# A change to a kernel

A Trainium2 kernel in raw Bass. Each change is traced through the code before it is run; then its result is given, and at the end why.

## The inputs

From the reference program:

~~~python
kernel_name = 'mk_xattn_ffn_d4_seqx_r8_9103e9'
~~~

The reference program's inputs, by name, type and shape:

~~~text
x: float32 [64, 64, 256]
ctx_2048: float32 [64, 64, 256]
mask_BxSxS2_ff0: float32 [64, 64, 64]
mask_BxS2_bk0: bool [64, 64]
L0_xattn_wq: float32 [256, 256]
L0_xattn_bq: float32 [256]
L0_xattn_wk: float32 [256, 256]
L0_xattn_bk: float32 [256]
L0_xattn_wv: float32 [256, 256]
L0_xattn_bv: float32 [256]
L0_xattn_wo: float32 [256, 256]
L0_xattn_bo: float32 [256]
L0_ffn_Wq: float32 [256, 512]
L0_ffn_keys: float32 [4, 128, 2, 64]
L0_ffn_e_down: float32 [2048, 256]
L0_ffn_e_up: float32 [2048, 256]
L1_xattn_Wq: float32 [256, 256]
L1_xattn_Wg: float32 [256, 256]
L1_xattn_bg: float32 [256]
L1_xattn_Wkv: float32 [512, 256]
L1_xattn_Wo: float32 [256, 256]
L1_ffn_w_up_q: int32 [1024, 256]
L1_ffn_w_up_scale: float32 [1024, 4]
L1_ffn_b_up: float32 [1024]
L1_ffn_w_up_lora_a: float32 [256, 16]
L1_ffn_w_up_lora_b: float32 [16, 1024]
L1_ffn_w_down_q: int32 [256, 1024]
L1_ffn_w_down_scale: float32 [256, 16]
L1_ffn_b_down: float32 [256]
L1_ffn_w_down_lora_a: float32 [1024, 16]
L1_ffn_w_down_lora_b: float32 [16, 256]
L2_ffn_ln1_w: float32 [256]
L2_ffn_ln2_w: float32 [256]
L2_ffn_wq: float32 [256, 2048]
L2_ffn_wk: float32 [256, 2048]
L2_ffn_wv: float32 [256, 2048]
L2_ffn_wo: float32 [2048, 256]
L2_ffn_gate_w: float32 [16, 256]
L2_ffn_eg_w: float32 [16, 176, 256]
L2_ffn_eu_w: float32 [16, 176, 256]
L2_ffn_ed_w: float32 [16, 256, 176]
L2_ffn_sg_w: float32 [352, 256]
L2_ffn_su_w: float32 [352, 256]
L2_ffn_sd_w: float32 [256, 352]
L3_xattn_norm_w: float32 [256]
L3_xattn_wq: float32 [256, 256]
L3_xattn_wk: float32 [256, 256]
L3_xattn_wv: float32 [256, 256]
L3_xattn_wo: float32 [256, 256]
L3_xattn_wg: float32 [256, 256]
L3_ffn_gate_w: float32 [16, 256]
L3_ffn_wg: float32 [16, 256, 128]
L3_ffn_wu: float32 [16, 256, 128]
L3_ffn_wd: float32 [16, 128, 256]
~~~

## The kernel

This version passes the check below. Parts that the changes do not touch are left out, as marked.

~~~python
import concourse.bass as bass
from concourse import mybir
from contextlib import ExitStack
FP32 = mybir.dt.float32
FP32R = mybir.dt.float32r
BF16 = mybir.dt.bfloat16
U8 = mybir.dt.uint8
U32 = mybir.dt.uint32
I32 = mybir.dt.int32
ALU = mybir.AluOpType
ACT = mybir.ActivationFunctionType
AX = mybir.AxisListType
P = 128
B, S, D = 64, 64, 256
T = B * S
NG = T // P
C = D // P
TILE = 512
# ... lines 19 to 27 left out
        self.sem, self.per_tile, self.k = sem, per_tile, 0
# ... lines 29 to 35 left out
class Core:
    def __init__(self, nc, ctx, args):
        self.nc, self.args = nc, args
        self.x = ctx.enter_context(nc.sbuf_tensor("x", [P, NG * D], FP32))
        self.ident = ctx.enter_context(nc.sbuf_tensor("ident", [P, P], FP32))
        self.identb = ctx.enter_context(nc.sbuf_tensor("identb", [P, P], BF16))
        self.neghalf = ctx.enter_context(nc.sbuf_tensor("neghalf", [P, 16], FP32))
        self.x_in = ctx.enter_context(nc.semaphore("x_in"))
        self.bank = [ctx.enter_context(nc.psum_tensor(f"bank{i}", [P, 512], FP32)) for i in range(8)]
class Stage:
    def __init__(self, core, name):
        self.core, self.nc, self.name = core, core.nc, name
        self.ctx, self.sems = ExitStack(), []
    def sb(self, name, shape, dt=FP32):
        return self.ctx.enter_context(self.nc.sbuf_tensor(f"{self.name}_{name}", shape, dt))
    def passed(self):
        return self.sem("passed")
    def sem(self, name):
        s = self.ctx.enter_context(self.nc.semaphore(f"{self.name}_{name}"))
        self.sems.append(s)
        return s
# ... lines 57 to 84 left out
def dequant_block(core, st, wgs, wds, bup, bdn, NB):
    nc, args, bank = core.nc, core.args, core.bank
    H = NB * P
# ... lines 88 to 101 left out
    parts = [(ua[:, c * P:(c + 1) * P], ub[:, n * 512:(n + 1) * 512], wg[:, c, n * 512:(n + 1) * 512])
             for c in range(C) for n in range(H // 512)]
    parts += [(da[:, n * P:(n + 1) * P], db[:], wd[:, n, :]) for n in range(NB)]
    with nc.Block() as block:
# ... lines 106 to 110 left out
        def _(pe):
            pe.wait_ge(q_in, 16 * len(loads))
            for n, (rows, cols, target) in enumerate(parts):
# ... lines 114 to 116 left out
                nc.tensor.matmul(bank[n % 4][:, 0:width], rows, cols, start=True, stop=True).then_inc(lora, 1)
        @block.vector
        def _(dve):
# ... lines 120 to 128 left out
            for n, (w, parts_) in enumerate(((wg, wgs), (wd, wds))):
                dve.wait_ge(hi_made, n + 1)
                nc.vector.tensor_tensor(out=parts_[1][:], in0=w[:], in1=parts_[0][:], op=ALU.subtract)
        @block.scalar
        def _(act):
            act.wait_ge(added, len(parts))
            nc.scalar.activation(wgs[0][:], wg[:], ACT.Copy).then_inc(hi_made, 1)
            nc.scalar.activation(wds[0][:], wd[:], ACT.Copy).then_inc(hi_made, 1)
    tmp.close()
def ffn_stage(core, name, kind, front_kind, blocks, top_k=0, first=0, store=False):
    nc, args, bank, x = core.nc, core.args, core.bank, core.x
    st = Stage(core, name)
    sb, sem = st.sb, st.sem
    NB = blocks
    H = NB * P
    E = 16
    gated, peer, relu = kind == "gated", kind == "peer", kind == "relu"
    ln = front_kind == "ln"
    split = gated or relu
    if split:
        wgs = [sb(n, [P, C, H], FP32R) for n in ("wg_hi", "wg_lo")]
        wus = [sb(n, [P, C, H], FP32R) for n in ("wu_hi", "wu_lo")] if gated else None
        wds = [sb(n, [P, NB, D], FP32R) for n in ("wd_hi", "wd_lo")]
        hTs = [sb(n, [P, 2, C, TILE], FP32R) for n in ("hT_hi", "hT_lo")]
        hhs = [sb(n, [P, 2, TILE], FP32R) for n in ("hh_hi", "hh_lo")]
        PARTS = ((0, 0), (0, 1), (1, 0))
        hi_ready, lo_ready, hT_hi_ready = sem("hi_ready"), sem("lo_ready"), sem("hT_hi_ready")
    else:
        wg = sb("wg", [P, C, H])
        wd = sb("wd", [P, NB, D])
        hT = sb("hT", [P, C, TILE])
    hTf2 = [sb(f"hTf{n}", [P, C, TILE]) for n in range(2 if peer else 1)]
    hh = sb("hh", [P, 2, TILE])
    a = sb("a", [P, 2, TILE])
    b = sb("b", [P, 2, TILE]) if gated else None
    G, U, CW, Y, F = bank[0:2], bank[2:4], bank[4], bank[5:7], bank[7]
    RING = [U[0], U[1], F] if peer else [F]
# ... lines 166 to 170 left out
    y_used, hT_ready, hTf_ready = sem("y_used"), sem("hT_ready"), sem("hTf_ready")
    f_filled, f_emptied = sem("f_filled"), sem("f_emptied")
    if ln:
        xn = sb("xn", [P, GT, D])
        stats, mv = sb("stats", [P, GT, 6]), sb("mv", [P, GT, 2])
        ve, rstd = sb("ve", [P, GT]), sb("rstd", [P, GT])
        var_ready, rstd_ready, xn_ready = sem("var_ready"), sem("rstd_ready"), sem("xn_ready")
        ln_chain = Chain(sem("ln_chain"), 2)
    else:
# ... lines 180 to 190 stand in the diff
        bup, bdn = sb("bup", [P, NB]), sb("bdn", [P, D])
        y_sum = sem("y_sum")
        NF = NTR
        dequant_block(core, st, wgs, wds, bup, bdn, NB)
    if peer:
        NH = 4
        wq, bdk, qTs = sb("wq", [P, C, NH * P]), sb("bdk", [P, NH, 256]), sb("qTs", [P, NH, TILE])
# ... lines 198 to 201 left out
        sums, wtab = sb("sums", [P, 2, H]), sb("wtab", [P, H])
        cwT_all = sb("cwT_all", [P, 2, NB, TILE])
        sum_ready, sum_used = sem("sum_ready"), sem("sum_used")
        w_ready, cwT_ready, bdk_zero = sem("w_ready"), sem("cwT_ready"), sem("bdk_zero")
        peer_chain = Chain(sem("peer_chain"), GT * (7 + 1 + 6))
        NS, NW = 2, H // 512
        NF = GT * (NS + NW)
        assert NF % R == 0
    if peer:
        IN_RING, in_filled, in_emptied, NIN = [CW], sem("in_filled"), sem("in_emptied"), NTR + NH
    else:
        IN_RING, in_filled, in_emptied, NIN = RING, f_filled, f_emptied, NF
    def is_last_tile(t):
        return isinstance(t, int) and t == NT - 1
# ... lines 216 to 218 left out
    def norm_dve(dve, t):
# ... lines 220 to 233 left out
        for g in range(GT):
            i = nc.vector.tensor_scalar(xn[:, g, :], group_x(t, g), mv[:, g, 0:1], rstd[:, g:g + 1],
                                        ALU.subtract, ALU.mult)
# ... lines 237 to 247 left out
    def front_bank(pe, t, k):
        if some(t * NF + k + 1 - R):
            pe.wait_ge(f_emptied, t * NF + k + 1 - R)
# ... lines 251 to 258 left out
    def transposes_act(act, t, par):
        hTf = hTf2[par if peer else 0]
        if some(t - 1 if peer else t):
            act.wait_ge(hT_ready, t - 1 if peer else t)
        for c in range(C):
# ... lines 264 to 266 left out
            nc.scalar.activation(hTf[:, c, :], IN_RING[c % len(IN_RING)][:], ACT.Copy).then_inc(in_emptied, 1)
    def loaded_act(act, t, par):
        act.wait_ge(hTf_in, (t + 1) * 16)
        nc.scalar.activation(hTs[0][:, par, :, :], hTf[:], ACT.Copy).then_inc(hT_hi_ready, 1)
    def load_front_sp(sp, t):
        if some(t):
            sp.wait_ge(hT_ready, t)
        sp.dma_start(hTf[:], args["t_scratch"].rearrange("(c p) n -> p c n", p=P)[:, :, bass.ds(t * TILE, TILE)]).then_inc(hTf_in, 16)
# ... lines 275 to 279 left out
    def logits_pe(pe, t):
        hTf_wait(pe, t)
        F_ = front_bank(pe, t, NTR)
        for g in range(GT):
            for c in range(C):
                i = nc.tensor.matmul(F_[:, g * E:(g + 1) * E], hTf[:, c, g * P:(g + 1) * P], gw[:, c, :],
                                     start=(c == 0), stop=(c == C - 1))
        i.then_inc(f_filled, 1)
    def router_dve(dve, t):
        router_chain.begin(t)
        dve.wait_ge(f_filled, t * NF + NTR + 1)
        logits = F[:, 0:GT * E].rearrange("p (g e) -> p g e", e=E)
        wide = [P, GT, E]
        nc.vector.tensor_reduce(out=rmax[:], in_=logits, axis=AX.X, op=ALU.max).then_inc(router_chain.sem, 1)
        dve.wait_ge(router_chain.sem, router_chain.next())
        nc.vector.tensor_tensor(out=shifted[:], in0=logits, in1=rmax[:].unsqueeze(2).broadcast_to(wide),
                                op=ALU.subtract).then_inc(f_emptied, 1)
        dve.wait_ge(e_ready, t + 1)
        nc.vector.tensor_reduce(out=rsum[:], in_=pr[:], axis=AX.X, op=ALU.add).then_inc(router_chain.sem, 1)
        dve.wait_ge(router_chain.sem, router_chain.next())
        nc.vector.reciprocal(rmax[:], rsum[:]).then_inc(router_chain.sem, 1)
        dve.wait_ge(router_chain.sem, router_chain.next())
        nc.vector.tensor_tensor(out=pr[:], in0=pr[:], in1=rmax[:].unsqueeze(2).broadcast_to(wide), op=ALU.mult).then_inc(router_chain.sem, 1)
        dve.wait_ge(router_chain.sem, router_chain.next())
        dve.sem_inc(passed, 1)
        for g in range(GT):
            i = nc.vector.max(m8[:, g, :], pr[:, g, :])
        i.then_inc(router_chain.sem, 1)
        dve.wait_ge(router_chain.sem, router_chain.next())
        nc.vector.tensor_tensor(out=pm[:], in0=pr[:], in1=m8[:, :, top_k - 1:top_k].broadcast_to(wide), op=ALU.is_ge).then_inc(router_chain.sem, 1)
        dve.wait_ge(router_chain.sem, router_chain.next())
        nc.vector.tensor_tensor(out=pm[:], in0=pm[:], in1=pr[:], op=ALU.mult).then_inc(router_chain.sem, 1)
        dve.wait_ge(router_chain.sem, router_chain.next())
        nc.vector.tensor_reduce(out=rsum[:], in_=pm[:], axis=AX.X, op=ALU.add).then_inc(router_chain.sem, 1)
        dve.wait_ge(router_chain.sem, router_chain.next())
        nc.vector.reciprocal(rmax[:], rsum[:]).then_inc(router_chain.sem, 1)
        dve.wait_ge(router_chain.sem, router_chain.next())
        dve.wait_ge(cw_init, 2)
        if some((t - 1) * NF + NF):
            dve.wait_ge(f_filled, (t - 1) * NF + NF)
        nc.vector.tensor_tensor(out=cw[:, :, 32:32 + E], in0=pm[:], in1=rmax[:].unsqueeze(2).broadcast_to(wide), op=ALU.mult)
        nc.vector.tensor_tensor(out=cw[:, :, 0:E], in0=pm[:], in1=rmax[:].unsqueeze(2).broadcast_to(wide),
                                op=ALU.mult).then_inc(cw_done, 1)
        router_chain.end()
    def router_act(act, t):
        act.wait_ge(f_emptied, t * NF + NTR + 1)
        nc.scalar.activation(pr[:], shifted[:], ACT.Exp).then_inc(e_ready, 1)
    def cwT_pe(pe, t):
        pe.wait_ge(cw_done, t + 1)
        F_ = front_bank(pe, t, NF - 1)
        for g in range(GT):
            i = nc.tensor.transpose(F_[:, g * P:(g + 1) * P], cw[:, g, :], core.ident[:])
        i.then_inc(f_filled, 1)
# ... lines 333 to 340 stand in the diff
        hTf = hTf2[par]
        hTf_wait(pe, t)
        for h in heads:
            F_ = input_bank(pe, t, NTR + h)
            for c in range(C):
                i = nc.tensor.matmul(F_[:], wq[:, c, h * P:(h + 1) * P], hTf[:, c, :], start=(c == 0), stop=(c == C - 1))
            i.then_inc(in_filled, 1)
    def queries_act(act, t, heads):
        for h in heads:
            act.wait_ge(in_filled, t * NIN + NTR + h + 1)
            nc.scalar.activation(qTs[:, h, :], CW[:], ACT.Copy).then_inc(in_emptied, 1)
# ... lines 352 to 364 left out
    def scores_act(act, t, g):
# ... lines 366 to 369 left out
        for n in range(NS):
            k = first_of_group(g) + n
            act.wait_ge(f_filled, t * NF + k + 1)
            nc.scalar.activation(sims[:, g % 2, 2 * n:2 * n + 2, :], RING[k % R][:].rearrange("p (h k) -> p h k", h=2),
                                 ACT.Copy).then_inc(f_emptied, 1)
    def pick_dve(dve, t, g):
        dve.wait_ge(f_emptied, t * NF + first_of_group(g) + NS)
# ... lines 377 to 407 left out
    def sum_pool(pool, t, g, h):
        n = (t * GT + g) * NH + h
        pool.wait_ge(f_emptied, t * NF + first_of_group(g) + NS)
# ... lines 411 to 415 left out
    def table_dve(dve, t, g, h):
        n = (t * GT + g) * NH + h
        dve.wait_ge(sum_ready, n + 1)
        if h == 0:
            if some(t * NF + first_of_table(g - 1) + NW if g else (t - 1) * NF + NF):
                dve.wait_ge(f_filled, t * NF + first_of_table(g - 1) + NW if g else (t - 1) * NF + NF)
# ... lines 422 to 429 left out
        if h == NH - 1:
            nc.vector.tensor_tensor(out=wtab[:, H - 1:H], in0=wtab[:, H - 1:H], in1=rest[:], op=ALU.add).then_inc(w_ready, 1)
# ... lines 432 to 439 left out
    def table_act(act, t, par, g):
        for n in range(NW):
            k = first_of_table(g) + n
            act.wait_ge(f_filled, t * NF + k + 1)
            dst = cwT_all[:, par, 4 * n:4 * n + 4, g * P:(g + 1) * P]
            nc.scalar.activation(dst, RING[k % R][:].rearrange("p (b t) -> p b t", t=P), ACT.Copy).then_inc(f_emptied, 1)
    def same_buffer(j):
        return 1 if NB % 2 and j == 0 else 2
    def projected(out, ws, par, j):
        for n, (pw, ph) in enumerate(PARTS):
# ... lines 450 to 453 left out
    def down_pe(pe, t, j):
# ... lines 455 to 458 left out
        for g in range(GT):
            if split:
                for n, (ph, pw) in enumerate(PARTS):
# ... lines 462 to 465 left out
                i = nc.tensor.matmul(Y[g // 2][:, (g % 2) * D:(g % 2 + 1) * D], hh[:, j % 2, g * P:(g + 1) * P], wd[:, j, :],
                                     start=(j == 0 and g % 2 == 0), stop=(j == NB - 1), skip_group_check=True)
        i.then_inc(hh_used, 1)
    def block_pe(pe, t, par, j, before):
        n = t * NB + j + 1
# ... lines 471 to 478 stand in the diff
            pe.wait_ge(hh_ready if relu else a_ready, n - same_buffer(j))
        if split:
            projected(G[j % 2][:], wgs, par, j).then_inc(g_ready, 1)
        else:
            for c in range(C):
                i = nc.tensor.matmul(G[j % 2][:], wg[:, c, j * P:(j + 1) * P], hT[:, c, :], start=(c == 0), stop=(c == C - 1))
            i.then_inc(g_ready, 1)
        if gated:
            if some(n - same_buffer(j)):
                pe.wait_ge(b_ready, n - same_buffer(j))
# ... lines 489 to 494 stand in the diff
    def block_act(act, t, j):
        n = t * NB + j + 1
        act.wait_ge(g_ready, n)
        if relu:
# ... lines 499 to 504 left out
        else:
            if some(n - same_buffer(j)):
                act.wait_ge(b_ready if gated else hh_ready, n - same_buffer(j))
            nc.scalar.activation(a[:, j % 2, :], G[j % 2][:], ACT.Silu).then_inc(a_ready, 1)
        if gated:
# ... lines 510 to 512 left out
            nc.scalar.activation(hhs[0][:, j % 2, :], hh[:, j % 2, :], ACT.Copy).then_inc(hi_ready, 1)
    def block_pool(pool, t, j):
# ... lines 515 to 519 left out
        nc.gpsimd.tensor_tensor(out=hhs[1][:, j % 2, :], in0=hh[:, j % 2, :], in1=hhs[0][:, j % 2, :],
                                op=ALU.subtract).then_inc(lo_ready, 1)
    def block_dve(dve, t, par, j):
        n = t * NB + j + 1
        if peer and j == NB - 1 and not (isinstance(t, int) and t == NT - 1):
            hand_over_dve(dve, t + 1, 1 - par)
        if gated:
# ... lines 527 to 536 left out
        if peer:
            if j == 0:
                dve.wait_ge(f_emptied, (t + 1) * NF)
# ... lines 540 to 543 left out
    def hand_over_dve(dve, t, par):
        hTf_wait(dve, t)
        if some(t * NB):
            dve.wait_ge(g_ready, t * NB)
        nc.vector.tensor_copy(hT[:], hTf2[par][:]).then_inc(hT_ready, 1)
# ... lines 549 to 560 stand in the diff
        half = GT * D // 2
        for n in range(2):
            xt = x[:, bass.ds(t * (GT * D) + n * half, half)]
            i = nc.vector.tensor_tensor(out=xt, in0=Y[n][:], in1=xt, op=ALU.add)
        if relu:
# ... lines 566 to 570 left out
    NORM, TRANS, LOGITS, ROUTER, WEIGHTS, LOW = 0, 3, 4, 5, 8, 9 if gated else 4
# ... lines 572 to 578 left out
    def front_pe(pe, t, j):
        if ln and not peer and j == TRANS:
            transposes_pe(pe, t)
        if gated and j == LOGITS:
            logits_pe(pe, t)
        if gated and j == WEIGHTS:
            cwT_pe(pe, t)
        if peer and j in SCORES:
            scores_pe(pe, t, SCORES[j])
        if peer and j in TURN:
# ... lines 589 to 596 left out
    def front_act(act, t, par, j):
        if not peer and j == TRANS:
            if ln:
                transposes_act(act, t, par)
            else:
                loaded_act(act, t, par)
        if gated and j == ROUTER:
            router_act(act, t)
        if gated and j == WEIGHTS:
            cwT_act(act, t, par)
        if peer and j in SCORES:
            scores_act(act, t, SCORES[j])
        if peer and j in TURN:
            table_act(act, t, par, TURN[j])
    def pre_act(act, t, par, j):
        if j == PRE_TRANS:
            transposes_act(act, t, par)
        if j in PRE_QUERIES:
            queries_act(act, t, PRE_QUERIES[j])
        if j == PRE_SCORES:
            scores_act(act, t, 0)
    def front_dve(dve, t, par, j):
        if ln and not peer and j == NORM:
            norm_dve(dve, t)
# ... lines 621 to 626 stand in the diff
                peer_chain.begin(t)
            pick_dve(dve, t, PICK[j])
        if peer:
            for g, h in TABLE.get(j, []):
                table_dve(dve, t, g, h)
                if (g, h) == (GT - 1, NH - 1):
                    peer_chain.end()
    def pre_dve(dve, t, par, j):
        if j == PRE_NORM:
            norm_dve(dve, t)
    def front_pool(pool, t, j):
        if ln and not peer and j == NORM:
            norm_pool(pool, t)
        if peer:
# ... lines 641 to 645 left out
    loads = []
    if peer:
        tables_in = sem("tables_in")
        loads = [(wq[:], args["p_wq"].rearrange("(c p) h -> p c h", p=P))]
    QB = 4
# ... lines 651 to 657 stand in the diff
        n0, n1 = quad * QB, min(quad * QB + QB, NB)
        cols, src_cols = slice(n0 * P, n1 * P), slice((first + n0) * P, (first + n1) * P)
        parts = [(args[f"{name[:4]}_{n}"][c * P:(c + 1) * P, src_cols], raws[k * C + c][:, 0:(n1 - n0) * P],
# ... lines 661 to 667 stand in the diff
            if quad:
                if lo is None:
                    sp.wait_ge(w_hi_made, quad * len(raws))
# ... lines 671 to 685 stand in the diff
    with nc.Block() as block:
        @block.sync
        def _(sp):
            for out, in_ in loads:
                sp.dma_start(out, in_).then_inc(weights_in, 16)
            if peer:
# ... lines 692 to 699 left out
            if gated:
# ... lines 701 to 704 left out
            if gated:
                for quad in range(2, QUADS):
                    load_quad_sp(sp, quad)
# ... lines 708 to 716 left out
        n_in = 16 * (len(loads) + (2 if peer else 0))
# ... lines 718 to 724 left out
        def has_pre(t):
            return peer and not (isinstance(t, int) and t >= NT - 2)
        @block.tensor
        def _(pe):
            if n_in:
                pe.wait_ge(weights_in, n_in)
            if peer:
                for j in range(NB):
                    pre_pe(pe, 0, 0, j)
            for j in range(NB):
                front_pe(pe, 0, j)
                if peer:
                    pre_pe(pe, 1, 1, j)
            def tile(t, par):
                for j in range(NB):
                    block_pe(pe, t, par, j, (t, j - 1) if j else None if is_first(t) else (t - 1, NB - 1))
# ... lines 741 to 744 left out
            all_tiles(pe, tile)
            down_pe(pe, NT - 1, NB - 1)
        @block.scalar
        def _(act):
# ... lines 749 to 758 stand in the diff
                        split_act(act, next_quad(t, j))
                    block_act(act, t, j)
                    if not is_last_tile(t):
# ... lines 762 to 779 stand in the diff
                for j in range(NB):
                    if next_quad(t, j):
                        split_dve(dve, next_quad(t, j))
                    early = peer and j == 0
                    if early and not is_last_tile(t):
                        front_dve(dve, t + 1, 1 - par, j)
                    block_dve(dve, t, par, j)
                    if j == 0 and not is_first(t):
                        residual_dve(dve, t - 1)
                    if not early and not is_last_tile(t):
# ... lines 790 to 797 stand in the diff
        def _(pool):
# ... lines 799 to 804 stand in the diff
                    nc.gpsimd.memset(cw[:, :, 32 * n + E:32 * n + E + 1], 1.0).then_inc(cw_init, 1)
            if peer:
                for j in range(NB):
                    pre_pool(pool, 0, j)
            for j in range(NB):
                front_pool(pool, 0, j)
                if peer:
# ... lines 812 to 822 left out
def peer_stage(core):
    nc, args, bank, x = core.nc, core.args, core.bank, core.x
    st = Stage(core, "peer")
    sb, sem = st.sb, st.sem
    PU = 256
    PG = PU // P
    PT = T // PU
    E = 2048
    NB = E // P
# ... lines 832 to 847 left out
    cwT = sb("cwT", [P, 2, NB, PU])
# ... lines 849 to 851 left out
    var_ready, rstd_ready, xn_ready, hT_ready = sem("var_ready"), sem("rstd_ready"), sem("xn_ready"), sem("hT_ready")
# ... lines 853 to 893 left out
    def transposes_pe(pe, t, par):
        pe.wait_ge(xn_ready, t + 1)
        in_free(pe, t, TR)
        F = in_bank(par, TR)
# ... lines 898 to 901 left out
    def transposes_act(act, t, par):
        if some(t):
            act.wait_ge(hT_ready, t)
        in_wait(act, t, TR)
        nc.scalar.activation(hTf[:].rearrange("p c t -> p (c t)"), in_bank(par, TR)[:], ACT.Copy).then_inc(in_emptied, 1)
    def hand_over_dve(dve, t, par):
# ... lines 908 to 910 left out
        nc.vector.tensor_copy(hT[par][:], hTf[:]).then_inc(hT_ready, 1)
    def queries_pe(pe, t, par):
        pe.wait_ge(in_emptied, t * NIN + TR + 1)
        for n in range(2):
            in_free(pe, t, Q0 + n)
            F = in_bank(par, Q0 + n)
# ... lines 917 to 922 left out
    def queries_act(act, t, par):
        for n in range(2):
            in_wait(act, t, Q0 + n)
            nc.scalar.activation(qT[:, 2 * n:2 * n + 2, :].rearrange("p h t -> p (h t)"), in_bank(par, Q0 + n)[:],
                                 ACT.Copy).then_inc(in_emptied, 1)
# ... lines 928 to 937 left out
    def scores_act(act, t, par, g):
# ... lines 939 to 941 left out
        for n in range(2):
            u = S0 + 2 * g + n
            in_wait(act, t, u)
            nc.scalar.activation(sims[:, g, 2 * n:2 * n + 2, :].rearrange("p h k -> p (h k)"), in_bank(par, u)[:],
                                 ACT.Copy).then_inc(in_emptied, 1)
# ... lines 947 to 998 left out
        before = (t * PG + g) * MASKS
# ... lines 1000 to 1023 left out
    def table_act(act, t, par, g, n):
# ... lines 1025 to 1027 left out
        nc.scalar.activation(cwT[:, par, 4 * n:4 * n + 4, g * P:(g + 1) * P], TB[n % 2][:].rearrange("p (b t) -> p b t", t=P),
                             ACT.Copy).then_inc(t_emptied, 1)
    def up_pe(pe, t, par, p):
# ... lines 1031 to 1033 left out
        if p == 0:
            pe.wait_ge(hT_ready, t + 1)
# ... lines 1036 to 1049 left out
    def weigh_dve(dve, t, par, p):
# ... lines 1051 to 1056 left out
        nc.vector.tensor_tensor(out=hh[:, p % 2, :], in0=a[:, p % 2, :],
                                in1=cwT[:, par, 2 * p:2 * p + 2, :].rearrange("p b t -> p (b t)"), op=ALU.mult).then_inc(hh_ready, 1)
# ... lines 1059 to 1186 left out
def self_attention_stage(core):
    nc, args, bank, x = core.nc, core.args, core.bank, core.x
    st = Stage(core, "mha")
    sb, sem = st.sb, st.sem
    NH, HD = 16, 128
    SCALE = float(HD) ** -0.5
    EPS = 1e-6
    QUAD = 4
    wqs, wks, wvs = ([sb(f"{n}_{part}", [P, C, NH * HD], FP32R) for part in ("hi", "lo")] for n in ("wq", "wk", "wv"))
    RAWS = 4
    raw = sb("raw", [P, RAWS, QUAD * HD])
# ... lines 1198 to 1213 left out
    Q, K, V, Y = bank[0], bank[1], bank[2], bank[6:8]
# ... lines 1215 to 1220 left out
    hT_ready = sem("hT_ready")
    q_ready, k_ready, qs_ready, ks_ready = sem("q_ready"), sem("k_ready"), sem("qs_ready"), sem("ks_ready")
    s_ready, s_read, e_ready, p_ready = sem("s_ready"), sem("s_read"), sem("e_ready"), sem("p_ready")
# ... lines 1224 to 1229 left out
    f_filled, f_emptied = sem("f_filled"), sem("f_emptied")
# ... lines 1231 to 1234 left out
    def front_dve(dve, t):
        norm_chain.begin(t)
        for g in range(GT):
            i = nc.vector.bn_stats(stats[:, g, :], group_x(t, g))
        i.then_inc(norm_chain.sem, 1)
        dve.wait_ge(norm_chain.sem, norm_chain.next())
        dve.sem_inc(passed, 1)
        for g in range(GT):
            i = nc.vector.bn_aggr(mv[:, g, :], stats[:, g, :])
        i.then_inc(norm_chain.sem, 1)
        dve.wait_ge(norm_chain.sem, norm_chain.next())
        nc.vector.tensor_scalar(ve[:], mv[:, :, 1], LN_EPS, None, ALU.add).then_inc(var_ready, 1)
        dve.wait_ge(rstd_ready, t + 1)
        nc.vector.tensor_tensor(out=ms[:], in0=rstd[:], in1=rstd[:], op=ALU.mult).then_inc(norm_chain.sem, 1)
        dve.wait_ge(norm_chain.sem, norm_chain.next())
        nc.vector.tensor_tensor(out=ms[:], in0=ms[:], in1=mv[:, :, 1], op=ALU.mult).then_inc(ms_ready, 1)
        dve.wait_ge(r1_ready, t + 1)
        if some((t - 1) * C):
            dve.wait_ge(t_filled, (t - 1) * C)
        for g in range(GT):
            i = nc.vector.tensor_scalar(xr[:, g, :], group_x(t, g), mv[:, g, 0:1], rr[:, g:g + 1], ALU.subtract, ALU.mult)
        i.then_inc(xr_ready, 1)
        norm_chain.end()
# ... lines 1258 to 1267 left out
    def front_pe(pe, t):
# ... lines 1269 to 1271 left out
        for c in range(C):
            if some(t * C + c):
                pe.wait_ge(f_emptied, t * C + c)
# ... lines 1275 to 1277 left out
    def front_act(act, t):
        if some(t - 1):
            act.wait_ge(stored, 16 * (t - 1))
        for c in range(C):
            act.wait_ge(f_filled, t * C + c + 1)
            for pair in range(2):
                half = slice(2 * pair * P, 2 * (pair + 1) * P)
                i = nc.scalar.activation(hTf[:, c, half].rearrange("p (b g k) -> p g b k", b=2, k=S),
                                         V[:, half].rearrange("p (g b k) -> p g b k", b=2, k=S), ACT.Copy, scale=ln1[:, c:c + 1])
            i.then_inc(f_emptied, 1)
    def hand_over_dve(dve, t):
        dve.wait_ge(f_emptied, (t + 1) * C)
# ... lines 1290 to 1295 left out
        nc.vector.tensor_tensor(out=hTs[1][:], in0=hTf[:], in1=hTs[0][:], op=ALU.subtract).then_inc(hT_ready, 1)
# ... lines 1297 to 1301 left out
    NS = len(SPLIT)
    def load_quad_sp(sp, quad):
        cols = slice(quad * QUAD * HD, (quad + 1) * QUAD * HD)
        for n, (w, src, c) in enumerate(SPLIT):
# ... lines 1306 to 1308 left out
            sp.dma_start(raw[:, k % RAWS, :], args[src][c * P:(c + 1) * P, cols]).then_inc(raw_in[k % RAWS], 16)
    def split_act(act, quad):
        cols = slice(quad * QUAD * HD, (quad + 1) * QUAD * HD)
        for n, (w, src, c) in enumerate(SPLIT):
            k = quad * NS + n
            act.wait_ge(raw_in[k % RAWS], 16 * (k // RAWS + 1))
            nc.scalar.activation(w[0][:, c, cols], raw[:, k % RAWS, :], ACT.Copy).then_inc(hi_made, 1)
    def split_dve(dve, quad):
        cols = slice(quad * QUAD * HD, (quad + 1) * QUAD * HD)
        for n, (w, src, c) in enumerate(SPLIT):
            k = quad * NS + n
            dve.wait_ge(hi_made, k + 1)
            nc.vector.tensor_tensor(out=w[1][:, c, cols], in0=raw[:, k % RAWS, :], in1=w[0][:, c, cols], op=ALU.subtract).then_inc(lo_made, 1)
    def next_quad(t, s):
        return s // QUAD + 1 if isinstance(t, int) and t == 0 and s % QUAD == 0 and s < NH - QUAD else None
    def project_pe(pe, t, s):
        total = t * NH + s
        if s == 0:
            pe.wait_ge(hT_ready, t + 1)
# ... lines 1328 to 1341 left out
        if s == FRONT + 1 and not (isinstance(t, int) and t == NT - 1):
            pe.wait_ge(f_emptied, (t + 2) * C)
# ... lines 1344 to 1350 left out
    def project_act(act, t, s):
# ... lines 1352 to 1355 left out
        nc.scalar.activation(qs[:, s % 2, :], Q[:], ACT.Copy).then_inc(qs_ready, 1)
# ... lines 1357 to 1360 left out
        nc.scalar.activation(vs[:, (s // QUAD) % 2, s % QUAD, :], V[:], ACT.Copy).then_inc(v_emptied, 1)
# ... lines 1362 to 1380 left out
    def softmax_dve(dve, t, s):
# ... lines 1382 to 1392 left out
        nc.vector.tensor_tensor(out=p_, in0=p_, in1=smax[:].unsqueeze(2).broadcast_to(wide),
                                op=ALU.subtract).then_inc(shifted, 1)
    def exp_act(act, t, s):
        n, p_ = t * NH + s, pr[:, s % 2, :, :]
        act.wait_ge(shifted, n + 1)
        nc.scalar.activation(p_, p_, ACT.Exp).then_inc(e_ready, 1)
    def normalize_dve(dve, t, s):
        n, wide, p_ = t * NH + s, [P, GT, S], pr[:, s % 2, :, :]
        dve.wait_ge(e_ready, n + 1)
# ... lines 1402 to 1464 left out
    def tail_dve(dve, t):
# ... lines 1466 to 1468 left out
        dve.wait_ge(f_filled, (t + 2) * C if not (isinstance(t, int) and t == NT - 1) else NT * C)
# ... lines 1470 to 1505 left out
    def tail_pe(pe, t):
        pe.wait_ge(tn_ready, t + 1)
        pe.wait_ge(v_emptied, (t + 1) * NH + TAIL + 1 if not (isinstance(t, int) and t == NT - 1) else NT * NH)
# ... lines 1509 to 1514 left out
    def tail_act(act, t):
        if isinstance(t, int) and t == NT - 1:
            act.wait_ge(stored, 16 * t)
        act.wait_ge(hT_ready, t + 2 if not (isinstance(t, int) and t == NT - 1) else NT)
        for c in range(C):
            act.wait_ge(t_filled, t * C + c + 1)
            nc.scalar.activation(tT[:, c, :], V[:], ACT.Copy, scale=ln2[:, c:c + 1]).then_inc(t_emptied, 1)
    def tail_sp(sp, t):
        sp.wait_ge(t_emptied, (t + 1) * C)
        sp.dma_start(args["t_scratch"].rearrange("(c p) n -> p c n", p=P)[:, :, bass.ds(t * TILE, TILE)], tT[:]).then_inc(stored, 16)
# ... lines 1525 to 1632 left out
UNIT = 256
# ... lines 1634 to 1641 left out
def is_first(t):
    return isinstance(t, int) and t == 0
def is_last(t):
    return isinstance(t, int) and t == NU - 1
def quantize_weights_block(core, name, srcs):
    nc, bank = core.nc, core.bank
    st = Stage(core, name)
    sb, sem = st.sb, st.sem
# ... lines 1650 to 1655 left out
    with nc.Block() as block:
        @block.sync
        def _(sp):
            for n, (src, _, _) in enumerate(srcs):
                sp.dma_start(w[:, n * C:(n + 1) * C, :], src.rearrange("(c p) i -> p c i", p=P)).then_inc(w_in, 16)
# ... lines 1661 to 1664 left out
        def _(dve):
# ... lines 1666 to 1677 left out
            nc.vector.tensor_scalar(qw[:], wr[:], MAGIC, None, ALU.subtract).then_inc(chain.sem, 1)
# ... lines 1679 to 1702 left out
def head_attention_stage(core, name, quant):
    nc, args, bank, x = core.nc, core.args, core.bank, core.x
    st = Stage(core, name)
    sb, sem = st.sb, st.sem
    NH, HD, BU = 16, 16, UNIT // S
# ... lines 1708 to 1737 left out
    scored, s_read, m_ready, e_ready = (sem(n) for n in ("scored", "s_read", "m_ready", "e_ready"))
# ... lines 1739 to 1763 left out
    INPUT, KEYS, QUERIES = range(3)
    LAST, V0, V1 = (3, 4, 5) if quant else (5, 3, 4)
    SB = [bank[0:2], bank[2:4]]
    OB = [bank[4], bank[5]]
    FB = [bank[6], bank[7]]
# ... lines 1769 to 1776 left out
    def norm_dve(dve, t):
# ... lines 1778 to 1789 left out
        if quant:
# ... lines 1791 to 1808 left out
            nc.vector.scalar_tensor_tensor(out=qx[:].rearrange("p g d -> p (g d)"), in0=xn[:].rearrange("p g d -> p (g d)"), scalar=MAGIC,
                                           in1=fixed[:, 1:2].broadcast_to([P, GU * D]), op0=ALU.subtract, op1=ALU.add).then_inc(xn_ready, 1)
# ... lines 1811 to 1833 left out
    def keys_pe(pe, t, par):
        pe.wait_ge(ctx_in[par], (t // 2 + 1) * n_ctx)
        F = fbank(pe, t, KEYS)
# ... lines 1837 to 1870 left out
    def input_pe(pe, t):
        pe.wait_ge(xn_ready, t + 1)
        F = fbank(pe, t, INPUT)
        src, idt = (qx, core.identb) if quant else (xn, core.ident)
        F = F[:].bitcast(BF16) if quant else F
# ... lines 1876 to 1881 left out
    def input_act(act, t, par):
        fwait_filled(act, t, INPUT)
        if quant:
            nc.scalar.activation(hT_of(par)[:].rearrange("p c t -> p (c t)"), FB[INPUT % 2][:].bitcast(BF16)[:, 0:C * UNIT],
                                 ACT.Copy).then_inc(emptied[INPUT % 2], 1)
# ... lines 1887 to 1890 left out
    def queries_pe(pe, t, par):
        pe.wait_ge(emptied[INPUT % 2], t * 3 + INPUT // 2 + 1)
        F = fbank(pe, t, QUERIES)
# ... lines 1894 to 1904 left out
    def queries_dve(dve, t):
# ... lines 1906 to 1909 left out
        F = FB[QUERIES % 2]
# ... lines 1911 to 1923 left out
    def values_pe(pe, t, par, n):
        F = fbank(pe, t, (V0, V1)[n])
# ... lines 1926 to 1939 left out
    def transposed_queries_pe(pe, t):
        F = fbank(pe, t, LAST)
# ... lines 1942 to 1946 left out
    def gate_pe(pe, t, par, slot, k):
        F = fbank(pe, slot, k)
# ... lines 1949 to 1980 left out
    def neg_dve(dve, t, par):
# ... lines 1982 to 1984 left out
        nc.vector.tensor_scalar(neg[par][:], kp, 1.0, BIG, ALU.subtract, ALU.mult).then_inc(m_chain.sem, 1)
# ... lines 1986 to 2006 left out
    def exp_act(act, t, g):
# ... lines 2008 to 2011 left out
        i.then_inc(e_ready, 1)
    def transpose_pe(pe, t, g):
        n = t * GU + g
        pe.wait_ge(e_ready, n + 1)
# ... lines 2016 to 2039 left out
    def result_dve(dve, t, par, g):
# ... lines 2041 to 2072 left out
        nc.vector.scalar_tensor_tensor(out=oq[:], in0=o[:], scalar=MAGIC, in1=fixed[:, 1:2].broadcast_to([P, D]),
                                       op0=ALU.subtract, op1=ALU.add).then_inc(on_ready, 1)
    def result_pe(pe, t, g):
        n = t * GU + g
        pe.wait_ge(on_ready, n + 1)
        src, idt = (oq, core.identb) if quant else (o, core.ident)
        F = OB[g][:].bitcast(BF16) if quant else OB[g]
# ... lines 2080 to 2082 left out
    def result_act(act, t, g):
# ... lines 2084 to 2087 left out
        F = OB[g][:].bitcast(BF16) if quant else OB[g]
        nc.scalar.activation(oT[:].rearrange("p c t -> p (c t)"), F[:, 0:C * P], ACT.Copy).then_inc(oT_ready, 1)
# ... lines 2090 to 2098 left out
    def residual_dve(dve, t, par, g):
# ... lines 2100 to 2103 left out
        if not quant:
            dve.wait_ge(emptied[LAST % 2], NU * 3 + 1 if isinstance(t, int) and t == NU - 1 else (t + 2) * 3)
# ... lines 2106 to 2126 left out
    def load_ctx(sp, t, par):
# ... lines 2128 to 2137 left out
        src = args["ctxT"].rearrange("(c p) n -> p c n", p=P)[:, :, bass.ds(t * UNIT, UNIT)]
        sp.dma_start(ctxT[par][:], src).then_inc(ctx_in[par], 16)
# ... lines 2140 to 2284 left out
def linear_attention_stage(core):
    nc, args, bank, x = core.nc, core.args, core.bank, core.x
    st = Stage(core, "lin")
    sb, sem = st.sb, st.sem
# ... lines 2289 to 2314 left out
        sem(n) for n in ("kv_filled", "kv_ready", "o_ready", "on_ready", "oT_filled", "oT_ready", "y_ready", "y_used"))
    norm_chain = Chain(sem("norm_chain"), 2)
    out_chain = Chain(sem("out_chain"), GU * 3)
    KEYS, INPUT, VALUES, QUERIES, GATE = 0, 1, 2, 3, 4
    ORDER = {0: [KEYS, VALUES, GATE], 1: [INPUT, QUERIES]}
    KV = [bank[0], bank[1], bank[2], bank[3]]
    OB = [bank[4], bank[5]]
    FB = [bank[6], bank[7]]
# ... lines 2323 to 2358 left out
    def keys_pe(pe, t, par):
        pe.wait_ge(ctx_in[par], (t // 2 + 1) * 16)
        F = fbank(pe, t, KEYS)
# ... lines 2362 to 2366 left out
    def values_pe(pe, t, par):
        F = fbank(pe, t, VALUES)
# ... lines 2369 to 2380 left out
    def input_pe(pe, t):
        pe.wait_ge(xn_ready, t + 1)
        F = fbank(pe, t, INPUT)
# ... lines 2384 to 2391 left out
    def queries_pe(pe, t):
        emptied_wait(pe, t, INPUT)
        F = fbank(pe, t, QUERIES)
# ... lines 2395 to 2399 left out
    def gate_pe(pe, t):
        F = fbank(pe, t, GATE)
# ... lines 2402 to 2602 left out
def memory_attention_stage(core):
    nc, args, bank, x = core.nc, core.args, core.bank, core.x
    st = Stage(core, "mem")
    sb, sem = st.sb, st.sem
# ... lines 2607 to 2623 left out
    hT_filled, hT_ready, scored, s_read, m_ready, e_ready = (sem(n) for n in ("hT_filled", "hT_ready", "scored", "s_read", "m_ready", "e_ready"))
    p_ready, pT_filled, pT_ready, y_ready, y_used = (sem(n) for n in ("p_ready", "pT_filled", "pT_ready", "y_ready", "y_used"))
    norm_chain, soft_chain = Chain(sem("norm_chain"), 2), Chain(sem("soft_chain"), 3)
    FB, SB, TB, YB = bank[0], bank[1], bank[2], bank[3]
# ... lines 2628 to 2668 left out
        par = t % BUFS
# ... lines 2670 to 2724 left out
        par = t % BUFS
# ... lines 2726 to 2736 left out
        par = t % BUFS
# ... lines 2738 to 2793 left out
def routed_stage(core):
    nc, args, bank, x = core.nc, core.args, core.bank, core.x
    st = Stage(core, "moe3")
    sb, sem = st.sb, st.sem
    E, K = 16, 2
# ... lines 2799 to 2802 left out
    gw, wgu, wd = sb("gw", [P, C, E]), sb("wgu", [P, C, E, 2, P]), sb("wd", [P, E, D])
# ... lines 2804 to 2839 left out
    turned, hTf_ready, logits_ready, shifted, e_ready = (sem(n) for n in ("turned", "hTf_ready", "logits_ready", "shifted", "e_ready"))
# ... lines 2841 to 2847 left out
    b_turned, hT_ready, gu_ready, a_ready, hh_ready, hh_turned, hhT_ready, down_ready, y_ready = (
        sem(n) for n in ("b_turned", "hT_ready", "gu_ready", "a_ready", "hh_ready", "hh_turned", "hhT_ready", "down_ready", "y_ready"))
# ... lines 2850 to 3208 left out
        core = Core(nc, ctx, args)
# ... lines 3210 to 3292 left out
    arrays, args = {}, {}
    for name, v in lay_out(inputs).items():
        arrays[f"in_{name}_dram"] = v
        args[name] = nc.dram_tensor(f"in_{name}_dram", v.shape, mybir.dt.from_np(v.dtype), kind="ExternalInput").ap()
# ... lines 3297 to 3307 left out
~~~

## The check

Each version is built for the chip and then run in the instruction-level simulator with its race detector on. The run must end, and the outputs must be finite and agree with the reference within bounds. A version can fail by a data race, a semaphore race, a deadlock, NaN or inf, wrong values, a read of memory that it has not written, or a refusal by the build. The simulator fills memory that was never written with NaN and refuses most reads of bytes that still belong to an earlier tile.

## Change 1, to the kernel above

~~~diff
--- before.py
+++ after.py
@@ -180,11 +180,12 @@
         hTf_in = sem("hTf_in")
     NTR = C if ln else 0
     if gated:
-        sel, gw = sb("sel", [64, H], FP32R), sb("gw", [P, C, E])
+        sel, gw = sb("sel", [P, H], FP32R), sb("gw", [P, C, E])
         shifted, pr, pm, cw = sb("shifted", [P, GT, E]), sb("pr", [P, GT, E]), sb("pm", [P, GT, E]), sb("cw", [P, GT, P])
         rmax, rsum, m8 = sb("rmax", [P, GT]), sb("rsum", [P, GT]), sb("m8", [P, GT, 8])
-        cwTf, cwT_hi, cwT = sb("cwTf", [64, TILE]), sb("cwT_hi", [64, TILE], FP32R), sb("cwT", [64, 2, TILE], FP32R)
-        e_ready, cw_done, cw_zeroed, cw_init, cwTf_ready = sem("e_ready"), sem("cw_done"), sem("cw_zeroed"), sem("cw_init"), sem("cwTf_ready")
+        cwTf, cwT_hi, cwT = sb("cwTf", [64, TILE]), sb("cwT_hi", [64, TILE], FP32R), sb("cwT", [P, 2, TILE], FP32R)
+        e_ready, cw_done, cw_zeroed, cw_init, cwT_ready = sem("e_ready"), sem("cw_done"), sem("cw_zeroed"), sem("cw_init"), sem("cwT_ready")
+        sel_zeroed = sem("sel_zeroed")
         router_chain = Chain(sem("router_chain"), 9)
         NF = NTR + 2
     if relu:
@@ -333,8 +334,10 @@
     def cwT_act(act, t, par):
         act.wait_ge(f_filled, (t + 1) * NF)
         if some(t):
-            act.wait_ge(hT_ready, t)
+            act.wait_ge(cwT_ready, t)
         nc.scalar.activation(cwT[0:32, par, :], F[0:32, :], ACT.Copy)
+        if isinstance(t, int) and t < 2:
+            nc.scalar.activation(cwT[64:P, par, :], F[64:P, :], ACT.Copy)
         nc.scalar.activation(cwT_hi[32:64, :], F[32:64, :], ACT.Copy)
         nc.scalar.activation(cwTf[32:64, :], F[32:64, :], ACT.Copy).then_inc(f_emptied, 1)
     def queries_pe(pe, t, par, heads):
@@ -471,8 +474,8 @@
         if peer and is_first(t) and j == 0:
             pe.wait_ge(tables_in, 32)
         if gated and is_first(t) and j % QB == 0:
-            pe.wait_ge(w_lo_made, (j // QB + 1) * (len(raws) - 1))
-            pe.wait_ge(w_hi_made, (j // QB + 1) * len(raws))
+            pe.wait_ge(w_lo_made, (j // QB) * (len(raws) - 1) + 2 * C)
+            pe.wait_ge(w_hi_made, (j // QB) * len(raws) + 2 * C)
         if j == 0:
             pe.wait_ge(hT_ready, t + 1)
         if some(n - same_buffer(j)):
@@ -489,6 +492,11 @@
             projected(U[j % 2][:], wus, par, j).then_inc(u_ready, 1)
             if some(n - 1):
                 pe.wait_ge(hh_ready, n - 1)
+            if j == 0:
+                pe.wait_ge(cwT_ready, t + 1)
+            if is_first(t) and j % QB == 0:
+                pe.wait_ge(w_lo_made, (j // QB + 1) * (len(raws) - 1))
+                pe.wait_ge(w_hi_made, (j // QB + 1) * len(raws))
             nc.tensor.matmul(CW[:], sel[:, j * P:(j + 1) * P], cwT[:, par, :], start=True, stop=True).then_inc(cw_ready, 1)
         if before is not None:
             down_pe(pe, *before)
@@ -549,12 +557,13 @@
     def low_dve(dve, t, par):
         if not ln:
             dve.wait_ge(hT_hi_ready, t + 1)
-        if NF:
+        elif NF:
             dve.wait_ge(f_emptied, (t + 1) * NF)
-        if gated:
-            nc.vector.tensor_tensor(out=cwT[32:64, par, :], in0=cwTf[32:64, :], in1=cwT_hi[32:64, :], op=ALU.subtract)
         nc.vector.tensor_tensor(out=hTs[1][:, par, :, :], in0=hTf[:], in1=hTs[0][:, par, :, :],
                                 op=ALU.subtract).then_inc(hT_ready, 1)
+    def low_weights_dve(dve, t, par):
+        dve.wait_ge(f_emptied, (t + 1) * NF)
+        nc.vector.tensor_tensor(out=cwT[32:64, par, :], in0=cwTf[32:64, :], in1=cwT_hi[32:64, :], op=ALU.subtract).then_inc(cwT_ready, 1)
     def residual_dve(dve, t):
         dve.wait_ge(hh_used, (t + 1) * NB)
         xt = x[:, bass.ds(t * (GT * D), GT * D)]
@@ -621,6 +630,8 @@
         if gated and j == ROUTER:
             router_dve(dve, t)
         if split and j == LOW:
+            if gated:
+                low_weights_dve(dve, t, par)
             low_dve(dve, t, par)
         if peer and j in PICK:
             if PICK[j] == 0:
@@ -651,7 +662,7 @@
     QUADS = -(-NB // QB)
     if gated:
         loads = [(gw[:], args[name[:4] + "_gate"].rearrange("(c p) e -> p c e", p=P))]
-        raws = [sb(f"raw{n}", [P, QB * P]) for n in range(2 * C)] + [sb("raw_wd", [P, QB, D]), sb("raw_sel", [64, QB * P])]
+        raws = [sb(f"raw{n}", [P, QB * P]) for n in range(2 * C)] + [sb("raw_wd", [P, QB, D]), sb("raw_sel", [P, QB * P])]
         raw_in = [sem(f"raw_in{n}") for n in range(len(raws))]
         w_hi_made, w_lo_made = sem("w_hi_made"), sem("w_lo_made")
     def quad_parts(quad):
@@ -661,7 +672,7 @@
                   w[0][:, c, cols], w[1][:, c, cols]) for k, (n, w) in enumerate((("wg", wgs), ("wu", wus))) for c in range(C)]
         parts.append((args[name[:4] + "_wd"][src_cols, :].rearrange("(n p) d -> p n d", p=P), raws[2 * C][:, 0:n1 - n0, :],
                       wds[0][:, n0:n1, :], wds[1][:, n0:n1, :]))
-        parts.append((args[name[:4] + "_sel"][:, src_cols], raws[2 * C + 1][:, 0:(n1 - n0) * P], sel[:, cols], None))
+        parts.append((args[name[:4] + "_sel"][:, src_cols], raws[2 * C + 1][0:64, 0:(n1 - n0) * P], sel[:, cols], None))
         return parts
     def load_quad_sp(sp, quad):
         for n, (src, raw, hi, lo) in enumerate(quad_parts(quad)):
@@ -671,15 +682,19 @@
                 else:
                     sp.wait_ge(w_lo_made, (quad - 1) * (len(raws) - 1) + n + 1)
             sp.dma_start(raw, src).then_inc(raw_in[n], 16)
-    def split_act(act, quad):
-        for n, (src, raw, hi, lo) in enumerate(quad_parts(quad)):
+    def split_act(act, quad, some_parts=slice(None)):
+        for n, (src, raw, hi, lo) in list(enumerate(quad_parts(quad)))[some_parts]:
             act.wait_ge(raw_in[n], 16 * (quad + 1))
+            if lo is None:
+                raw = raws[2 * C + 1][:, 0:raw.shape[1]]
+                act.wait_ge(sel_zeroed, 1)
             nc.scalar.activation(hi, raw, ACT.Copy).then_inc(w_hi_made, 1)
-    def split_dve(dve, quad):
-        for n, (src, raw, hi, lo) in enumerate(quad_parts(quad)):
+    def split_dve(dve, quad, some_parts=slice(None)):
+        for n, (src, raw, hi, lo) in list(enumerate(quad_parts(quad)))[some_parts]:
             if lo is not None:
                 dve.wait_ge(w_hi_made, quad * len(raws) + n + 1)
                 nc.vector.tensor_tensor(out=lo, in0=raw, in1=hi, op=ALU.subtract).then_inc(w_lo_made, 1)
+    GATE_UP, DOWN = slice(0, 2 * C), slice(2 * C, None)
     def next_quad(t, j):
         quad = j // QB + 1
         return quad if gated and is_first(t) and j % QB == 0 and quad < QUADS else None
@@ -749,10 +764,17 @@
             if peer:
                 for j in range(NB):
                     pre_act(act, 0, 0, j)
-            for j in range(NB):
-                front_act(act, 0, 0, j)
-                if peer:
-                    pre_act(act, 1, 1, j)
+            if gated:
+                loaded_act(act, 0, 0)
+                split_act(act, 0, GATE_UP)
+                router_act(act, 0)
+                cwT_act(act, 0, 0)
+                split_act(act, 0, DOWN)
+            else:
+                for j in range(NB):
+                    front_act(act, 0, 0, j)
+                    if peer:
+                        pre_act(act, 1, 1, j)
             def tile(t, par):
                 for j in range(NB):
                     if next_quad(t, j):
@@ -762,18 +784,23 @@
                         front_act(act, t + 1, 1 - par, j)
                     if has_pre(t):
                         pre_act(act, t + 2, par, j)
-            if gated:
-                split_act(act, 0)
             all_tiles(act, tile)
         @block.vector
         def _(dve):
             if peer:
                 for j in range(NB):
                     pre_dve(dve, 0, 0, j)
-            for j in range(NB):
-                front_dve(dve, 0, 0, j)
-                if peer:
-                    pre_dve(dve, 1, 1, j)
+            if gated:
+                low_dve(dve, 0, 0)
+                split_dve(dve, 0, GATE_UP)
+                router_dve(dve, 0)
+                low_weights_dve(dve, 0, 0)
+                split_dve(dve, 0, DOWN)
+            else:
+                for j in range(NB):
+                    front_dve(dve, 0, 0, j)
+                    if peer:
+                        pre_dve(dve, 1, 1, j)
             if peer:
                 hand_over_dve(dve, 0, 0)
             def tile(t, par):
@@ -790,8 +817,6 @@
                         front_dve(dve, t + 1, 1 - par, j)
                     if has_pre(t):
                         pre_dve(dve, t + 2, par, j)
-            if gated:
-                split_dve(dve, 0)
             all_tiles(dve, tile)
             residual_dve(dve, NT - 1)
         @block.gpsimd
@@ -799,6 +824,8 @@
             if peer:
                 nc.gpsimd.memset(bdk[:], 0.0).then_inc(bdk_zero, 1)
             if gated:
+                nc.gpsimd.memset(raws[2 * C + 1][64:P, :], 0.0).then_inc(sel_zeroed, 1)
+                pool.wait_ge(sel_zeroed, 1)
                 nc.gpsimd.memset(cw[:], 0.0).then_inc(cw_zeroed, 1)
                 pool.wait_ge(cw_zeroed, 1)
                 for n in range(2):
~~~

### Trace

1. The diff, hunk by hunk.
   - Allocation: `sel` 64 to 128 partitions, `cwT` 64 to 128 partitions. `cwTf_ready` becomes `cwT_ready`, and `sel_zeroed` is new.
   - `cwT_act`: the wait moves from `hT_ready` to `cwT_ready`, and a copy of `F[64:P]` (bank 7) is added for `t < 2`.
   - `block_pe`: the quad waits are lowered to gate/up only. The `cwT_ready` wait and the full quad waits stand before the CW matmul (bank 4).
   - `low_dve` is split. `low_weights_dve` now writes `cwT[32:64]`.
   - `front_dve`: calls both, weights first.
   - `raws`: `raw_sel` goes to 128 partitions, and its DMA writes rows 0:64.
   - `split_act`/`split_dve`: take a slice of parts. The sel copy covers 128 rows after `sel_zeroed`.
   - Prologues on ACT and DVE: reordered for gated, with the old `split_*(0)` calls removed.
   - Pool: memset of `raw_sel[64:P]`.

2. Space. SBUF reserves a tile's bytes on all 128 partitions, so 64 to 128 partitions adds no bytes per partition. One semaphore is added net. Both close.

3. Who writes rows 64:128 of `sel`? The DMA fills `raws[5][0:64, ...]` and Pool zeroes `raws[5][64:P, :]` with `sel_zeroed` +1. ACT waits `raw_in[5] >= 16*(quad+1)` and `sel_zeroed >= 1`, then copies all 128 rows into `sel[:, cols]`. Later DMAs touch rows 0:64 only and wait `w_hi_made >= 6*quad`, so ACT has finished reading. The zeros persist for every quad. A short last quad is covered by `0:raw.shape[1]`.

4. Who writes rows 64:128 of `cwT`? `cwT_act(0, par 0)` runs in the prologue. `cwT_act(1, par 1)` runs inside tile 0, whose `t` is a Python int wherever `is_first` holds, so `t + 1` is int 1. Both halves are filled before tiles 0 and 1 read them. The source is `F[64:P]`, the transpose of `cw` columns 64..127. Pool's `memset(cw[:], 0.0)` clears these columns; only columns 16 and 48 receive 1.0, and the router writes 0:16 and 32:48. The extra 64 contraction rows are therefore 0*0, with no NaN. ACT may read PSUM, partitions 64..127 start on a quadrant, and no DVE or PE instruction shares F then: DVE finished with it at `f_emptied` 1, and the next PE write waits for the last copy's increment. No bank conflict arises.

5. Is the ACT write of `cwT` seen by PE? Only the final ACT copy increments `f_emptied`. The Trainium skill's PSUM page calls ScalarE's queue strict FIFO and says engine-attached updates fire at completion, so the last copy's increment follows the earlier ones. DVE waits `f_emptied >= (t+1)*NF`, with NF = 2 for the loaded front: 2 at t=0, 4 at t=1, 16 at t=7. It then increments `cwT_ready`, and PE waits `cwT_ready >= t+1` at j = 0 before the CW matmul. Rows 0:32, 32:64 and 64:128 are all covered.

6. Reuse of `cwTf` and `cwT_hi`: `cwT_act(t)` waits `cwT_ready >= t`, which is `low_weights_dve(t-1)` complete. The old `hT_ready` would no longer be precise in the prologue, and the wait was changed with it. Closed.

7. Quad waits on PE, with `len(raws)` = 6 and C = 2. At j=0: `w_lo_made >= 4`, `w_hi_made >= 4`, which are parts 0..3, the gate and up pairs. Before CW: lo >= 5, hi >= 6, adding wd and sel. At j=4: 9 and 10, then 10 and 12. Parts are split in order on each engine (GATE_UP, DOWN, then whole quads), so the counts name those parts. `down_pe` for block 0 runs in j=1, after j=0's full wait; block 3's runs at j=4, still quad 0. The wd read is covered.

8. Prologue deadlock check. ACT: `loaded_act(0)`, hi of parts 0..3, `router_act` (`f_emptied >= 1`), `cwT_act` (`f_filled >= 2`), parts 4, 5. DVE: `low_dve(0)` (`hT_hi_ready >= 1`), lo of parts 0..3, router, `low_weights_dve` (`f_emptied >= 2`), part 4. PE: logits give `f_filled` 1; cwT after `cw_done` 1 gives 2. DVE's router needs `e_ready` 1 from ACT, which depends on DVE's `shifted`, already issued. `cw_init` 2 comes from Pool, which waits only for its own memsets. SP's quad 0 loads carry no wait in `load_quad_sp`. Quad 1 part 4 needs lo >= 5, which comes after `low_weights_dve(0)`; nothing earlier on ACT or DVE needs quad 1. No cycle is present.

9. Does the early `hT_ready` free `hTf` too soon? Formerly `low_dve` waited `f_emptied >= (t+1)*NF`, which implied `logits_pe(t)` had finished reading `hTf`. In the new prologue `low_dve(0)` waits only `hT_hi_ready`, so `hT_ready` = 1 can precede `logits_pe(0)`. `load_front_sp(1)` waits only `hT_ready >= 1` and rewrites the single `hTf`. By that wait alone it would race with the logits matmuls.

10. What else precedes that DMA on SP? The call sites are in the omitted parts around lines 692 to 716. `if gated:` at 700, four unseen lines, then `if gated:` again with `range(2, QUADS)` show quads 0 and 1 issued before the second loop and some non-gated code possibly between. If `load_front_sp(1)` follows quad 1, SP has already waited `w_lo_made >= 5` for part 4. DVE makes that increment after `low_weights_dve(0)`, hence after `f_emptied >= 2` and `f_filled >= 1`: logits done, and DMA ordered. If it stood before quad 1 the race would be real. The printed lines do not show it there, so the point stays an open risk, not a finding.

11. Later tiles. In `front_dve` at j = 9, `low_weights_dve` precedes `low_dve`. The DVE wait `f_emptied >= (t+1)*2` blocks the queue, so `hT_ready` t+1 again implies that the logits matmuls are done. For t=1 the next load waits `hT_ready >= 2`; for the middle and last tiles likewise. `hTs[par]` and `cwT[par]` are rewritten at j = 3, 8 and 9 of the preceding tile, whose `g_ready` progress implies that the older tile on that parity has left PE.

12. Non-gated users of `low_dve`: with `ln` the `elif NF` wait remains. Without `ln` and relu, NF = NTR = 0 and there was no such wait before. A gated stage with an `ln` front would lack `hTf_in` in the new prologue. The stage calls are left out, and the loaded front is the one that `t_scratch` serves.

13. Weighing. The zero rows, counts and cross-engine order all hold. The riskiest access is the DMA of tile 1 into `hTf` against `logits_pe(0)`, closed by quad 1's `sp.wait_ge(w_lo_made, (quad - 1) * (len(raws) - 1) + n + 1)` if it stands ahead of that load, as the loop split suggests. The forecast is a pass, with a data race there as the main alternative.

Verdict before the run: it passes the check (chance of passing: 77 in 100).

### Result

The version passed the check. It also gave the right result on a Trainium2 chip.

## Why change 1 passed

A near version failed with a data race:

~~~text
RaceCondition: Serialization hazard (Pool instruction with Q7 core 0 writing SBUF partitions 64-79 then Pool instruction with Q7 core 4 writing SBUF partitions 64-79): the earlier instruction is Pool instruction #281 and engine Pool is only synchronized with Pool instructions through #280 when the current instruction issues; two Q7 cores both reading, or both writing, the same 16 SBUF partitions at the same time can corrupt data and hang the Pool engine (seen on trn2 hardware). Make the Pool engine wait for the earlier instruction's completion before it issues the current one.
Earlier instruction:
[cut]
~~~

From that version to this one:

~~~diff
--- before.py
+++ after.py
@@ -826,4 +826,5 @@
             if gated:
                 nc.gpsimd.memset(raws[2 * C + 1][64:P, :], 0.0).then_inc(sel_zeroed, 1)
+                pool.wait_ge(sel_zeroed, 1)
                 nc.gpsimd.memset(cw[:], 0.0).then_inc(cw_zeroed, 1)
                 pool.wait_ge(cw_zeroed, 1)
~~~

The change puts a new Pool memset of `raws[2 * C + 1][64:P, :]` ahead of `nc.gpsimd.memset(cw[:], 0.0)`; in the near version nothing stands between them. The two buffers are distinct, so the bytes do not conflict. The core assignment does. The Q7 cores are counted from the operand's start partition: in the first memset, which starts at 64, core 0 takes partitions 64-79. In the second, which starts at 0 and covers 128 partitions, core 4 takes them. The GPSIMD page says that consecutive Pool instructions are no barrier between cores, so core 4 can begin its share while core 0 is still writing.

The passing version puts `pool.wait_ge(sel_zeroed, 1)` between them. The first memset carries `.then_inc(sel_zeroed, 1)`, so Pool issues the second only after all of the first has completed. The near version lacks exactly that wait. Its message names a Pool write by Q7 core 0 and then one by core 4, both on partitions 64-79, with Pool synchronized only through #280 while the earlier instruction is #281. It asks for a Pool wait on the earlier instruction. The rule on two cores in the same 16 partitions comes from the message; the ordering fact is also on the skill page. The following 1.0 memsets were already guarded by `pool.wait_ge(cw_zeroed, 1)`.

The trace in hindsight. The forecast was right, but the decisive risk was never tested. Step 1 gives the last hunk as "Pool: memset of `raw_sel[64:P]`"; the hunk also adds `pool.wait_ge(sel_zeroed, 1)`. Step 8 mentions Pool's waits only for deadlock. Step 13 is false in "The riskiest access is the DMA of tile 1 into `hTf`": the near version's run shows the race between the two Pool memsets, held off by that wait.

Steps 3 to 7 hold on recount: zero rows, 4 and 4, 5 and 6, then 9 and 10, 10 and 12. Step 10 rested on left-out lines and a guess about the order of loads on SP; the pass shows no hazard in `hTf` that the checker reports, though the order of calls on SP, on which the closing wait depends, is not printed. Step 12 also rested on stage calls left out.

To carry over. When a Pool memset starting at a nonzero partition is placed next to another Pool instruction with a different start, map each one's Q7 cores from its own start partition.
